# A change to a kernel

A Trainium2 kernel in raw Bass. Each change is traced through the code before it is run; then its result is given, and at the end why.

## The inputs

The reference program's inputs, by name, type and shape:

~~~text
x: float32 [6250, 128]
src: int32 [200000]
dst: int32 [200000]
edge_attr_2: float32 [200000, 2]
L0_gnn_W1: float32 [258, 128]
L0_gnn_b1: float32 [128]
L0_gnn_gamma: float32 [128]
L0_gnn_beta: float32 [128]
L0_gnn_W2: float32 [128, 128]
L0_gnn_b2: float32 [128]
L1_gnn_W0: float32 [128, 128]
L1_gnn_b0: float32 [128]
L1_gnn_W1: float32 [128, 128]
L1_gnn_b1: float32 [128]
L1_gnn_W2: float32 [128, 128]
L1_gnn_b2: float32 [128]
~~~

## The kernel

This version passes the check below. Parts that the changes do not touch are left out, as marked.

~~~python
import concourse.bass as bass
from concourse import mybir
from contextlib import ExitStack
F32 = mybir.dt.float32
I32 = mybir.dt.int32
BF16 = mybir.dt.bfloat16
U16 = mybir.dt.uint16
ALU = mybir.AluOpType
ACT = mybir.ActivationFunctionType
AX = mybir.AxisListType.X
NODES, EDGES, D, P = 6250, 200000, 128, 128
B = -(-NODES // P)
# ... lines 13 to 35 left out
def general_path(nc, sem, t, out):
# ... lines 37 to 41 left out
    with ctx:
# ... lines 43 to 89 left out
        stat = sb("stat", [P, 4])
# ... lines 91 to 132 left out
        def node_pass(name, loads, transposed, weights, compute, stores, rows_last=P, before=None):
# ... lines 134 to 146 left out
            def vector(eng, chain):
                base = chain.at
                with eng.Fori(0, NODE_TILES) as i:
# ... lines 150 to 154 left out
                    if transposed is not None:
                        nc.vector.memset(stat[:, 3:4], 0.0).then_inc(ready, 1)
# ... lines 157 to 160 left out
                    nc.vector.memset(stat[:, 3:4], 0.0).then_inc(done, 1)
# ... lines 162 to 183 left out
        def inverse_root(c, name, i, to, of, t):
            before = roots[name]
            nc.vector.memset(stat[:, 3:4], 0.0).then_inc(root_asked, 1)
# ... lines 187 to 213 left out
        def edge_pass(name, key, src_rows=None, dst_rows=None, compute=None, sum_to=None, all_sum=False, after=None):
# ... lines 215 to 250 left out
            def vector(eng, chain):
                base, steps = chain.at, (compute.steps if compute else 0) + (8 if sum_to is not None else 0)
                with eng.Fori(0, EDGE_TILES) as i:
# ... lines 254 to 270 left out
                    nc.vector.memset(stat[:, 3:4], 0.0).then_inc(formed, 1)
# ... lines 272 to 276 left out
                    else:
                        nc.vector.memset(stat[:, 2:3], 0.0).then_inc(updated, 1)
                        eng.wait_ge(updated, i + 1)
                chain.at = base + EDGE_TILES * steps
                if after:
                    eng.wait_ge(products, EDGE_TILES + 1)
                    after(chain)
# ... lines 284 to 330 left out
        edge_pass("mean", None, p_table, q_table, hidden, all_sum=True, after=take_mean)
# ... lines 332 to 345 left out
        def signal_mean(eng, c):
            nc.vector.memset(stat[:, 3:4], 0.0).then_inc(mean_taken, 1)
        programs["vector"].append(signal_mean)
        programs["tensor"].append(lambda eng: eng.wait_ge(mean_taken, 1))
        edge_pass("var", None, p_table, q_table, squares, all_sum=True, after=take_scale)
# ... lines 351 to 359 left out
        def first_norm(c):
# ... lines 361 to 366 left out
            layer_norm(c, nb[:, :], na[:, :], n_out[:, :], stat, "first")
        root_service("first", root[:, 0:1], stat[:, 1:2], NODE_TILES)
# ... lines 369 to 391 left out
        def last_norm(c):
# ... lines 393 to 395 left out
            layer_norm(c, nb[:, :], na[:, :], n_out[:, :], stat, "last")
        root_service("last", root[:, 0:1], stat[:, 1:2], NODE_TILES)
# ... lines 398 to 421 left out
def build(nc, t, out):
# ... lines 423 to 429 left out
    with outer:
# ... lines 431 to 435 left out
        V = nc.vector
# ... lines 437 to 445 left out
        S = {n: sem(n) for n in """src_in attr_in const_in weights_in xT_in dv dve_start pe_start ints_done fields_done attr_hi rec_out proj_ready p_done q_done hi res mid low
             hot_ready base_ready based orank_ready prod_ready prod_used cells_ready turned rows_ready hsd_ready hsd_used t_read
             pa_ready a_ready a_final y_ready r_ready pool_step gq_ready deg_out fits_ready pf_in q3_in phase1""".split()}
# ... lines 449 to 481 left out
        p3 = sb("p3", [P, B, 3, D], BF16)
# ... lines 483 to 487 left out
        with early:
# ... lines 489 to 505 left out
            with one:
# ... lines 507 to 514 left out
                p3_raw = p3[:].rearrange("p b m d -> p (b m d)")
# ... lines 516 to 526 left out
                abuf = [in_ring.take(B * P).rearrange("p (b d) -> p b d", b=B) for u in range(2)]
# ... lines 528 to 541 left out
                r_in = [in_x1f.take(D) for u in range(2)]
                ra, rb, rc, pool_a, pool_b, pool_c = (in_x1f.take(D) for _ in range(6))
                w1 = sb("w1", [P, 2, D]); wrep = sb("wrep", [P, D]); wa = sb("wa", [P, 2, D])
# ... lines 545 to 550 left out
                tt = [sb(f"tt{u}", [P, 2]) for u in range(2)]; into = [sb(f"into{u}", [P, 1]) for u in range(2)]
# ... lines 552 to 556 left out
                pA = [ps(f"pA{u}", [P, 512]) for u in range(2)]; pY = [ps(f"pY{u}", [P, 512]) for u in range(2)]
                pX = ps("pX", [P, 512])
                loads = [(w1[:], t["w1"][0:2 * D, :].rearrange("(a p) d -> p a d", a=2)), (wrep[:], t["wrep"]), (masks[:], t["masks"]),
                         (wa[:, 0, :], t["w1"][2 * D:2 * D + 1, :].to_broadcast([P, D])), (wa[:, 1, :], t["w1"][2 * D + 1:2 * D + 2, :].to_broadcast([P, D])),
# ... lines 561 to 568 left out
                def sp_1(sp):
# ... lines 570 to 581 left out
                    def load_rec(c, u):
                        col = offs[0:1, bass.ds(c, 1)] if not isinstance(c, int) else offs[0:1, c:c + 1]
# ... lines 584 to 595 left out
                    def step(s, m, par, bkt, h_, a_, y_, st_):
                        if isinstance(s, int) and s == B:
# ... lines 598 to 600 left out
                        if bkt and not (isinstance(s, int) and (s == 0 or s == B - 1)):
                            put(sp, S["prod_ready"], s)
                            load_rec(s + 1, 1 - par)
                        if y_:
                            if not (isinstance(s, int) and s < 5):
                                put(sp, S["gq_ready"], s - 4)
                            rows = slice((s - 3) * P, (s - 2) * P) if isinstance(s, int) else bass.ds((s - 3) * P, P)
                            sp.dma_start(qp[1 - par], pq_dram[:, rows, :].rearrange("a p d -> p a d")).then_inc(qp_in[1 - par], 16)
                        if h_:
                            one = slice(s - 1, s) if isinstance(s, int) else bass.ds(s - 1, 1)
                            put(sp, S["rows_ready"], s)
                            sp.dma_start(lrow_dram[:, :, one, :].rearrange("b f c s -> b f (c s)"), rows_t[1 - par][0:B, 0:2, :]).then_inc(rows_out[1 - par], 16)
                            for j in range(3):
                                sp.dma_start(arow_dram[:, 6 * j:6 * j + 6, one, :].rearrange("b f c s -> b f (c s)"), rows_t[1 - par][0:B, 2:8, :]).then_inc(rows_out[1 - par], 16)
                        if a_:
                            two = slice(s - 2, s - 1) if isinstance(s, int) else bass.ds(s - 2, 1)
                            put(sp, S["a_final"], s - 1)
                            sp.dma_start(at_dram[two].rearrange("a p b d -> (a p) (b d)"), abuf[par].rearrange("p b d -> p (b d)")).then_inc(a_out[par], 16)
                    drive(sp, step)
                    for u in range(2):
                        sp.wait_ge(rows_out[u], 64 * ((B + 1 - u) // 2))
                        sp.wait_ge(a_out[u], 16 * ((B + 1 - u) // 2))
                    sp.wait_ge(S["t_read"], B + 1)
                    sp.dma_start(deg_dram.rearrange("a (b p) -> p (a b)", p=P), deg_all[:], allow_slow_non_contiguous=True).then_inc(S["deg_out"], 16)
                    sp.wait_ge(S["deg_out"], 16)
                def pool_1(pool):
                    def step(s, m, par, bkt, h_, a_, y_, st_):
                        if a_:
                            diagonal = abuf[par][:, s - 2:s - 1, :] if isinstance(s, int) else abuf[par][:, bass.ds(s - 2, 1), :]
                            put(pool, S["a_ready"], s * 13 - 13)
                            nc.gpsimd.tensor_tensor(diagonal, diagonal, identb[:].unsqueeze(1), ALU.add).then_inc(S["a_final"], 1)
                        if st_:
                            P_, Q_, R_ = qp[par][:, 0, :], qp[par][:, 1, :], r_in[par]
                            times = s - 3
                            pool.wait_ge(S["r_ready"], times)
                            nc.gpsimd.tensor_tensor(pool_a, R_, P_, ALU.subtract).then_inc(S["pool_step"], 1)
                            nc.gpsimd.tensor_scalar(pool_b, Q_, into[par][:, 0:1], None, ALU.mult).then_inc(S["pool_step"], 1)
                            pool.wait_ge(S["pool_step"], times * 5 - 3)
                            nc.gpsimd.tensor_tensor(gq, pool_b, pool_a, ALU.add).then_inc(S["pool_step"], 1)
                            pool.wait_ge(S["pool_step"], times * 5 - 2)
                            nc.gpsimd.tensor_tensor(pool_c, gq, pool_a, ALU.add).then_inc(S["pool_step"], 1)
                            nc.gpsimd.tensor_tensor(acc[:, 0:D], acc[:, 0:D], gq, ALU.add)
                            pool.wait_ge(S["pool_step"], times * 5 - 1)
                            nc.gpsimd.tensor_tensor(pool_b, pool_c, Q_, ALU.mult).then_inc(S["pool_step"], 1)
                            pool.wait_ge(S["pool_step"], times * 5)
                            nc.gpsimd.tensor_tensor(acc[:, D:2 * D], acc[:, D:2 * D], pool_b, ALU.add).then_inc(S["gq_ready"], 1)
                            pool.wait_ge(S["gq_ready"], times)
                    pool.wait_ge(S["const_in"], 16 * len(consts))
                    drive(pool, step)
                def pe_1(pe):
                    pe.wait_ge(S["dve_start"], COUNTED)
                    nc.tensor.matmul(pbk[:, 0:B], onesb[:], count_b[:], start=True, stop=True).then_inc(S["pe_start"], 1)
                    pe.wait_ge(S["dve_start"], WEIGHTS)
                    pe.wait_ge(S["xT_in"], 16)
                    def project(g, par, need):
                        if need:
                            pe.wait_ge(S["p_done"], need)
                            pe.wait_ge(S["q_done"], need)
                        for w, bank in ((0, pA[par]), (1, pY[par])):
                            for k in range(in_group[g]):
                                last = nc.tensor.matmul(bank[:, k * P:(k + 1) * P], xT[:, (g * 4 + k) * P:(g * 4 + k + 1) * P], w1[:, w, :], start=True, stop=True)
                        last.then_inc(S["proj_ready"], 1)
                    for g in range(13):
                        project(g, g % 2, g - 1 if g >= 2 else 0)
                    pe.wait_ge(S["dve_start"], QUAD)
                    nc.tensor.matmul(pbk[:, 64:67], ones_f[:], a2[:], start=True, stop=True).then_inc(S["pe_start"], 1)
                    def neighbours(s, par, half):
                        c, u = s - 2, par
                        for g in range(*HALVES[half]):
                            n = c * 13 + g
                            bank = pA[(g + u) % 2]
                            if not (isinstance(s, int) and n < 2):
                                pe.wait_ge(S["a_ready"], n - 1)
                            for k, b in enumerate(group(g)):
                                at = b - 4 * HALVES[half][0]
                                last = nc.tensor.matmul(bank[:, k * P:(k + 1) * P], hs[half][:, at // 2, :, at % 2], hd[half][:, at // 2, :, at % 2], start=True, stop=True)
                            last.then_inc(S["pa_ready"], 1)
                            for b in group(g):
                                at = b - 4 * HALVES[half][0]
                                nc.tensor.matmul(pS[:, b * 7:(b + 1) * 7], hs[half][:, at // 2, :, at % 2], cells[u][:, 2:9, b], start=False, stop=False)
                                last = nc.tensor.matmul(pX[:, 0:7], hd[half][:, at // 2, :, at % 2], cells[u][:, 2:9, b], start=b == 0, stop=b == B - 1)
                            if g == HALVES[half][1] - 1:
                                last.then_inc(S["hsd_used"], 1)
# ... lines 684 to 690 stand in the diff
                        if a_:
                            pe.wait_ge(S["hsd_ready"], (s - 2) * 2 + (half + 1))
                            if half == 0 and not (isinstance(s, int) and s < 3):
                                pe.wait_ge(S["t_read"], s - 2)
                        groups = neighbours(s, par, half) if a_ else range(*HALVES[half])
                        for g in groups:
                            if y_:
                                if g == 0:
                                    pe.wait_ge(S["a_final"], s - 2)
                                    if not (isinstance(s, int) and s < 5):
                                        pe.wait_ge(S["r_ready"], s - 4)
                                y_group(s, par, g)
                    def step(s, m, par, bkt, h_, a_, y_, st_):
                        if bkt:
                            pe.wait_ge(S["hot_ready"], s + 1)
                            if not (isinstance(s, int) and s == 0):
                                pe.wait_ge(S["cells_ready"], s)
                            for i in range(TPB):
                                last = nc.tensor.matmul(pbk[:, BASE:BASE + B], upper[:], hot_p[:, i // 2, :, i % 2], start=i == 0, stop=i == TPB - 1)
                            last.then_inc(S["base_ready"], 1)
                        if h_:
                            pe.wait_ge(S["cells_ready"], s)
                            if not (isinstance(s, int) and s < 2):
                                pe.wait_ge(S["rows_ready"], s - 1)
                            pe.nop(nofuse=True)
                            for f in range(8):
                                last = nc.tensor.transpose(ptr[0:B, f * P:(f + 1) * P], cells[1 - par][:, f, 0:B], identb[:])
                            last.then_inc(S["turned"], 1)
                        both(s, par, 0, a_, y_)
                        both(s, par, 1, a_, y_)
                        if bkt:
                            pe.wait_ge(S["prod_ready"], s + 1)
                            pe.wait_ge(S["orank_ready"], s + 1)
                            for i in range(TPB):
                                last = nc.tensor.matmul(pbk[:, 0:8 * B], orank[:, i // 2, :, i % 2], prod[:, :, i // 2, :, i % 2], start=i == 0, stop=i == TPB - 1)
                            last.then_inc(S["prod_used"], 1)
                    nc.tensor.matmul(pS[:, 0:B * 7], onesb[:], zerob[:], start=True, stop=False)
                    drive(pe, step)
                    nc.tensor.matmul(pS[:, 0:B * 7], onesb[:], zerob[:], start=False, stop=True).then_inc(S["pe_start"], 1)
                    pe.wait_ge(S["dve_start"], PLACED)
                    nc.tensor.matmul(pbk[:, 0:1], ones_f[:], placed[:], start=True, stop=True).then_inc(S["pe_start"], 1)
                def act_1(act):
                    act.dma_start(xT, t["xT"]).then_inc(S["xT_in"], 16)
                    act.wait_ge(S["attr_in"], 16)
                    nc.scalar.activation(recw[:, 4:6, :], attr_f, ACT.Copy).then_inc(S["attr_hi"], 1)
                    act.wait_ge(S["dve_start"], CLEARED)
                    for n, (f, of) in enumerate(((0, src_b), (2, src_i), (1, dst_b), (3, dst_i))):
                        act.wait_ge(S["ints_done"], n + 1)
                        nc.scalar.activation(recw[:, f, :], of, ACT.Identity, bias=(zero_col if f == 1 else one_col)[:, 0:1]).then_inc(S["fields_done"], 1)
                    act.wait_ge(S["dve_start"], ATTR_LEFT)
                    nc.scalar.activation(recw[:, 6:8, :], attr_r, ACT.Copy).then_inc(S["fields_done"], 1)
                    act.wait_ge(S["dve_start"], P3_FREE)
                    for g in range(14):
                        if g < 13:
                            w, u = in_group[g], g % 2
                            act.wait_ge(S["proj_ready"], g + 1)
                            if g >= 2:
                                act.wait_ge(proj_out[u], 48 * (g // 2))
                            nc.scalar.activation(qst[u][:, 0:w, :], pY[u][:, 0:w * P].rearrange("p (b d) -> p b d", d=D), ACT.Copy).then_inc(S["q_done"], 1)
                            act.wait_ge(S["p_done"], g + 1)
                            nc.scalar.activation(p3[:, 4 * g:4 * g + w, 0, :], pst[u][:, 0:w, :], ACT.Copy).then_inc(S["hi"], 1)
                            act.wait_ge(S["q_done"], g + 1)
                            nc.scalar.activation(q3st[u][:, 0:w, 0, :], qst[u][:, 0:w, :], ACT.Copy).then_inc(S["hi"], 1)
                        if g >= 1:
                            w, u = in_group[g - 1], (g - 1) % 2
                            act.wait_ge(S["res"], 2 * g - 1)
                            nc.scalar.activation(p3[:, 4 * g - 4:4 * g - 4 + w, 1, :], rp[u][:, 0:w, :], ACT.Copy).then_inc(S["mid"], 1)
                            act.wait_ge(S["res"], 2 * g)
                            nc.scalar.activation(q3st[u][:, 0:w, 1, :], rq[u][:, 0:w, :], ACT.Copy).then_inc(S["mid"], 1)
                    def evacuate(s, m, par):
                        c, u = s - 2, par
                        if not (isinstance(s, int) and s < 4):
                            act.wait_ge(a_out[u], 16 * (m - 1))
                            act.wait_ge(S["y_ready"], s - 3)
                        for g in range(13):
                            w = len(group(g))
                            act.wait_ge(S["pa_ready"], c * 13 + (g + 1))
                            nc.scalar.activation(abuf[u][:, 4 * g:4 * g + w, :], pA[(g + u) % 2][:, 0:w * P].rearrange("p (b d) -> p b d", d=P), ACT.Copy).then_inc(S["a_ready"], 1)
                    def step(s, m, par, bkt, h_, a_, y_, st_):
                        if bkt:
                            act.wait_ge(S["base_ready"], s + 1)
                            nc.scalar.activation(base_2[:], pbk[:, BASE:BASE + B].unsqueeze(2).to_broadcast([P, B, 2]), ACT.Copy).then_inc(S["based"], 1)
                        if h_:
                            act.wait_ge(S["turned"], s)
                            if not (isinstance(s, int) and s < 3):
                                act.wait_ge(rows_out[1 - par], 64 * (m - (1 - par)))
                            nc.scalar.activation(rows_t[1 - par][0:B, :, :].rearrange("p f s -> p (f s)"), ptr[0:B, :], ACT.Copy).then_inc(S["rows_ready"], 1)
                        if a_:
                            evacuate(s, m, par)
                        if bkt:
                            act.wait_ge(S["prod_used"], s + 1)
                            if not (isinstance(s, int) and s < 2):
# ... lines 783 to 785 left out
                            nc.scalar.activation(lo_all[:, :, s:s + 1] if isinstance(s, int) else lo_all[:, :, bass.ds(s, 1)], got[:, 0:1, :].rearrange("p f b -> p b f"), ACT.Copy)
                            nc.scalar.activation(cells[par][:, 0:8, 0:B], got, ACT.Copy).then_inc(S["cells_ready"], 1)
                    drive(act, step)
                def dve_1(dve):
# ... lines 790 to 808 left out
                    V.tensor_scalar(dst_i, dst_i, P - 1, None, ALU.bitwise_and).then_inc(S["ints_done"], 1)
                    dve.wait_ge(S["const_in"], 16 * len(consts))
                    pairs = [P, B, SAMP // 2, 2]
                    link(V.tensor_tensor(samp_lt, samp_b[:].rearrange("p (g u) -> p g u", u=2).unsqueeze(1).to_broadcast(pairs), iota_blk[:].unsqueeze(2).to_broadcast(pairs), ALU.is_lt))
                    link(V.tensor_reduce(out=count[:], in_=samp_lt.rearrange("p k g u -> p k (g u)"), op=ALU.add, axis=AX))
                    V.tensor_copy(count_b[:], count[:]).then_inc(S["dve_start"], 1)
                    dve.wait_ge(S["attr_in"], 16)
                    dve.wait_ge(S["attr_hi"], 1)
                    V.tensor_tensor(attr_r, attr_f, recw[:, 4:6, :], ALU.subtract).then_inc(S["dve_start"], 1)
                    dve.wait_ge(S["weights_in"], 16 * len(loads))
                    dve.wait_ge(S["pe_start"], TOTALED)
                    link(V.tensor_scalar(offs_f[:], pbk[0:1, 0:B], 1.0, 0.0, ALU.subtract, ALU.max))
                    V.tensor_scalar(offs[:], offs_f[:], float(SAMP_STEP), None, ALU.mult).then_inc(S["dve_start"], 1)
                    link(V.tensor_scalar(sgn[:], vec[:, 1, :], 0.0, 2.0, ALU.is_ge, ALU.mult))
                    link(V.tensor_scalar(sgn[:], sgn[:], -1.0, None, ALU.add))
                    both_sgn = sgn[:].unsqueeze(1).to_broadcast([P, 2, D])
                    link(V.tensor_tensor(w1[:], w1[:], both_sgn, ALU.mult))
                    link(V.tensor_tensor(vec[:, 0, :], vec[:, 0, :], sgn[:], ALU.mult))
                    V.memset(dummy[:], 0.0).then_inc(S["dve_start"], 1)
                    link(V.tensor_tensor(wa[:], wa[:], both_sgn, ALU.mult))
                    link(V.tensor_tensor(wrep[:], wrep[:], sgn[:], ALU.mult))
                    link(V.scalar_tensor_tensor(out=cf[0:3, 0:D], in0=cf[0:3, 0:D], scalar=2.0, in1=sgn[0:3, :], op0=ALU.mult, op1=ALU.mult))
                    link(V.memset(cf[0:1, D:2 * D], 1.0))
                    dve.wait_ge(S["fields_done"], 5)
                    V.tensor_tensor(recw[:, 8:10, :], attr_r, recw[:, 6:8, :], ALU.subtract).then_inc(S["fields_done"], 1)
                    V.memset(dummy[:], 0.0).then_inc(S["dve_start"], 1)
                    wb, wr = [ra.bitcast(BF16)[:, u * D:(u + 1) * D] for u in range(2)] + [rb.bitcast(BF16)[:, 0:D]], (rc, pool_a)
                    link(V.tensor_copy(wb[0], wrep[:]))
                    link(V.tensor_tensor(wr[0], wrep[:], wb[0], ALU.subtract))
                    link(V.tensor_copy(wb[1], wr[0]))
                    link(V.tensor_tensor(wr[1], wr[0], wb[1], ALU.subtract))
                    link(V.tensor_copy(wb[2], wr[1]))
                    link(V.tensor_scalar(wr[0], wb[0], masks[:, 0:1], None, ALU.mult))
                    link(V.scalar_tensor_tensor(out=wr[1], in0=wb[1], scalar=masks[:, 1:2], in1=wr[0], op0=ALU.mult, op1=ALU.add))
                    link(V.scalar_tensor_tensor(out=wv[:], in0=wb[2], scalar=masks[:, 2:3], in1=wr[1], op0=ALU.mult, op1=ALU.add))
                    for i in range(15):
                        if 0 <= i - 2:
                            g, w, u = i - 2, in_group[i - 2], (i - 2) % 2
                            dve.wait_ge(S["mid"], 2 * g + 1)
                            V.tensor_tensor(p3[:, 4 * g:4 * g + w, 2, :], rp[u][:, 0:w, :], p3[:, 4 * g:4 * g + w, 1, :], ALU.subtract).then_inc(S["low"], 1)
                            dve.wait_ge(S["mid"], 2 * g + 2)
                            V.tensor_tensor(q3st[u][:, 0:w, 2, :], rq[u][:, 0:w, :], q3st[u][:, 0:w, 1, :], ALU.subtract).then_inc(S["low"], 1)
                        if i < 13:
                            w, u = in_group[i], i % 2
                            dve.wait_ge(S["proj_ready"], i + 1)
                            if i >= 2:
                                dve.wait_ge(proj_out[u], 48 * (i // 2))
                            V.tensor_tensor(pst[u][:, 0:w, :], pA[u][:, 0:w * P].rearrange("p (b d) -> p b d", d=D), vec[:, 0:1, :].to_broadcast([P, w, D]), ALU.add).then_inc(S["p_done"], 1)
                        if 0 <= i - 1 < 13:
                            g, w, u = i - 1, in_group[i - 1], (i - 1) % 2
                            dve.wait_ge(S["hi"], 2 * g + 1)
                            V.tensor_tensor(rp[u][:, 0:w, :], pst[u][:, 0:w, :], p3[:, 4 * g:4 * g + w, 0, :], ALU.subtract).then_inc(S["res"], 1)
                            dve.wait_ge(S["hi"], 2 * g + 2)
                            V.tensor_tensor(rq[u][:, 0:w, :], qst[u][:, 0:w, :], q3st[u][:, 0:w, 0, :], ALU.subtract).then_inc(S["res"], 1)
                    dve.wait_ge(S["low"], 26)
                    dve.wait_ge(S["fields_done"], 6)
                    for j, (x_, y_) in enumerate(((0, 0), (0, 1), (1, 1))):
                        link(V.tensor_tensor(attr_p, attr_f[:, x_, :], attr_f[:, y_, :], ALU.mult))
                        link(V.tensor_reduce(out=a2[:, j:j + 1], in_=attr_p, op=ALU.add, axis=AX))
                    V.memset(dummy[:], 0.0).then_inc(S["dve_start"], 1)
                    dve.wait_ge(S["pe_start"], QUAD_SUMMED)
                    link(V.tensor_copy(a2_all[:], pbk[:, 64:67]))
                    link(V.tensor_scalar(a2_all[:, 1:2], a2_all[:, 1:2], 2.0, None, ALU.mult))
                    link(V.tensor_scalar(ra, wa[:, 0, :], a2_all[:, 0:1], None, ALU.mult))
                    link(V.scalar_tensor_tensor(out=rb, in0=wa[:, 1, :], scalar=a2_all[:, 1:2], in1=ra, op0=ALU.mult, op1=ALU.add))
                    link(V.tensor_tensor(ra, rb, wa[:, 0, :], ALU.mult))
                    link(V.tensor_scalar(rb, wa[:, 1, :], a2_all[:, 2:3], None, ALU.mult))
                    link(V.tensor_tensor(rc, rb, wa[:, 1, :], ALU.mult))
                    link(V.tensor_tensor(quad[:], ra, rc, ALU.add))
                    dve.wait_ge(S["rec_out"], 16)
                    dve.wait_ge(proj_out[0], 48 * 7)
                    dve.wait_ge(proj_out[1], 48 * 6)
                    def one_hot(to, of, pairs_):
                        dims = [P, pairs_, P, 2]
                        return V.tensor_tensor(to, iota_lo[:].unsqueeze(1).to_broadcast(dims), of.unsqueeze(2).to_broadcast(dims), ALU.is_equal)
                    def slot_hots(s, par, half):
                        c, u = s - 1, 1 - par
                        dve.wait_ge(S["cells_ready"], s)
                        if not (isinstance(s, int) and s < 2):
                            dve.wait_ge(S["hsd_used"], c * 2 + (half - 1))
# ... lines 889 to 895 stand in the diff
                        def mark(ins):
                            done[0] += 1
                            ins.then_inc(S["dv"], 1)
                            return done[0]
                        def after(n):
                            dve.wait_ge(S["dv"], base + n)
                        last_r = [0]
                        Y_ = pY[u]
                        def product(f):
                            dims = [P, TG, B, 2]
                            return V.tensor_tensor(prod[:, f, :, :, :], hot_p, rec[u][:, 2 + f, :].rearrange("p (g u) -> p g u", u=2).unsqueeze(2).to_broadcast(dims), ALU.mult)
                        def stat(k):
                            times = s - 3
# ... lines 909 to 934 stand in the diff
                            dve.wait_ge(rec_in[u], 16 * (m + 1))
                            block = iota_c[:, s:s + 1] if isinstance(s, int) else iota_c[:, bass.ds(s, 1)]
                            V.scalar_tensor_tensor(out=key[:], in0=rec[u][:, 1, :], scalar=block, in1=rec[u][:, 0, :], op0=ALU.is_equal, op1=ALU.mult)
                            twice = lambda f: rec[u][:, f, :].unsqueeze(2).to_broadcast([P, TPB, 2])
                            keyed = mark(V.scalar_tensor_tensor(out=key_2[:], in0=twice(1), scalar=block, in1=twice(0), op0=ALU.is_equal, op1=ALU.mult))
                            after(keyed)
                            pairs = key[:].rearrange("p (g u) -> p g u", u=2).unsqueeze(2)
                            dims = [P, TG, B, 2]
                            V.tensor_tensor(hot_p, iota_blk[:].unsqueeze(1).to_broadcast(dims), pairs.to_broadcast(dims), ALU.is_equal).then_inc(S["hot_ready"], 1)
                            dims = [P, TG, TPB, 2]
                            same = mark(V.tensor_tensor(sel[:, :, B:SEL, :], key_2[:].unsqueeze(1).to_broadcast(dims), pairs.to_broadcast(dims), ALU.is_equal))
                            dve.wait_ge(S["hot_ready"], s + 1)
                            if not (isinstance(s, int) and s == 0):
                                dve.wait_ge(S["prod_used"], s)
                            for f in range(4):
                                product(f)
                            after(same)
                            counted = mark(V.tensor_tensor(sel[:, :, B:SEL, :], sel[:, :, B:SEL, :], earlier, ALU.mult))
                            for f in range(4, 8):
                                last = product(f)
                            last.then_inc(S["prod_ready"], 1)
                            dve.wait_ge(S["based"], s + 1)
                            selected = mark(V.tensor_tensor(sel[:, :, 0:B, :], hot_p, base_2[:].unsqueeze(1).to_broadcast([P, TG, B, 2]), ALU.mult))
                            if st_:
                                stat(0)
                            after(counted)
                            after(selected)
                            first = mark(V.tensor_tensor(sel[:, :, 0:41, :], sel[:, :, 0:41, :], sel[:, :, 42:83, :], ALU.add))
                            if st_:
# ... lines 964 to 982 stand in the diff
                        if a_:
                            edge_totals()
                        if h_:
                            slot_hots(s, par, 1)
                        if isinstance(s, int):
                            n1[0] += done[0]
                            loop_base[0] = n1[0]
                        else:
                            assert done[0] == LINKS
                            n1[0] = loop_base[0] + LINKS * LOOPED
                    loop_base = [0]
                    drive(dve, step)
                    V.tensor_scalar(deg_all[:], in_degree[:], 1.0, None, ALU.add).then_inc(S["t_read"], 1)
                    dve.wait_ge(S["pe_start"], CLOSED)
                    link(V.tensor_reduce(out=placed[:], in_=counts[:, :, 6], op=ALU.add, axis=AX))
                    V.memset(dummy[:], 0.0).then_inc(S["dve_start"], 1)
                    dve.wait_ge(S["pe_start"], ALL_PLACED)
                    V.tensor_scalar(fits[:], pbk[:, 0:1], float(EDGES) - 0.5, None, ALU.is_gt).then_inc(S["fits_ready"], 1)
                    dve.wait_ge(S["fits_ready"], 1)
                phase_one = (sp_1, pool_1, pe_1, act_1, dve_1)
            two = ExitStack()
            with two:
                sb, ps = mk(two)
                T = [prod_raw[:, k * 24 * P:k * 24 * P + 2 * QCELLS[k] * P].rearrange("p (f s) -> p f s", f=2) for k in range(4)]
                ring_h = ring_f[:, B * 130:B * 130 + BW * P // 2].bitcast(BF16)
                PAIRS = (6, 6, 6, 7)
                hotf = [ring_h[:, k * 12 * P:(k * 12 + 2 * PAIRS[k]) * P].rearrange("p (g l u) -> p g l u", l=P, u=2) for k in range(4)]
                res = [ring_f[:, B * 130 + BW * P // 2 + u * 512:B * 130 + BW * P // 2 + min(u * 512 + 512, 2176)].rearrange("p (c d) -> p c d", d=D) for u in range(5)]
                x1_free = x1_f[:, X1_FREE:]
                zb = [x1_free[:, u * 768:min(u * 768 + 768, 3264)].bitcast(BF16).rearrange("p (c m d) -> p c m d", m=3, d=D) for u in range(5)]
                at_rows = [x1_free[:, 3264 + u * GR * P // 2:3264 + (u + 1) * GR * P // 2].bitcast(BF16).rearrange("p (g s) -> p g s", g=GR) for u in range(2)]
                mom = sb("mom", [P, B, 3]); xs = sb("xs", [4, 2 * D])
                psq = [sb(f"psq{u}", [P, 7, D]) for u in range(2)]
                wvb = sb("wvb", [P, 4, D], BF16); neg_g = sb("neg_g", [P, D]); bt = [sb(f"bt{u}", [P, D]) for u in range(4)]
                nb = [sb(f"nb{u}", [P, D], BF16) for u in range(3)]
                ph = [ps(f"ph{u}", [P, 512]) for u in range(4)]
                pSum = [ps(f"pSum{u}", [P, 512]) for u in range(2)]
                banks = [ph[u][:, :] for u in range(4)] + [pS[:, 0:P]]
                st = ps("st", [P, 512])
                def which(g):
                    return 4 if g == 12 else g % 4
                def users(b, g):
                    return b * 13 + (0 if g == 12 else g - 4 if g < 4 else g - 3)
                def bank_free(eng, s, b, g):
                    if not (isinstance(b, int) and b == 0 and (g < 4 or g == 12)):
                        eng.wait_ge(s, users(b, g))
                def each_block(eng, one_block, unroll):
                    one_block(0, 0, 0)
                    with eng.Fori(0, (B - 1) // unroll) as k:
                        for h in range(unroll):
                            one_block(k * unroll + (1 + h), k * (unroll // 2) + (1 + h) // 2, (1 + h) % 2)
                def sp_2(sp):
                    sp.wait_ge(S["rows_set"], 1)
                    def attributes(b, u):
                        rows = arow_dram[b:b + 1] if isinstance(b, int) else arow_dram[bass.ds(b, 1)]
                        for k in range(4):
                            n = 13 if k == 0 else 12
                            sp.dma_start(at_rows[u][32 * k:32 * k + AR, 0:n, :], rows.rearrange("a f (g k) s -> k (a f) g s", k=4)[k][:, 0:n, :]).then_inc(attr_rows[u], 16)
                    def quarter(b, k):
                        c0 = 4 * QUARTERS[k][0]
                        rows = lrow_dram[b:b + 1] if isinstance(b, int) else lrow_dram[bass.ds(b, 1)]
                        sp.dma_start(T[k], rows[:, :, c0:c0 + QCELLS[k], :].rearrange("a f c s -> a f (c s)").to_broadcast([P, 2, QCELLS[k] * P])).then_inc(t_in[k], 16)
                    attributes(0, 0)
                    sp.wait_ge(S["square_used"], 7)
                    for k in range(4):
                        quarter(0, k)
                    with sp.Fori(0, (B - 1) // 2) as i:
                        for h in range(2):
                            b = i * 2 + h
                            put(sp, S["mm_done"], b * 13 + 1)
                            attributes(b + 1, 1 - h)
                            for k in range(4):
                                put(sp, S["mm_done"], b * 13 + QUARTERS[k][1])
                                quarter(b + 1, k)
                def pool_2(pool):
                    pool.wait_ge(S["rows_set"], 1)
                def pe_2(pe):
                    pe.wait_ge(S["moments_in"], 1)
                    pe.wait_ge(S["pf_in"], 16)
                    for i in range(7):
# ... lines 1063 to 1073 left out
                    def hidden(b, m, u, g):
# ... lines 1075 to 1083 left out
                        for k, c in enumerate(group(g)):
                            nc.tensor.matmul(bank[:, k * P:(k + 1) * P], at_rows[u][:, g, :], wvb[:, k, :], start=True, stop=False)
                            at = (c - 4 * QUARTERS[q][0]) * P
                            p_b = p3[:, b:b + 1, :, :] if isinstance(b, int) else p3[:, bass.ds(b, 1), :, :]
                            for m3 in range(3):
                                nc.tensor.matmul(bank[:, k * P:(k + 1) * P], T[q][:, 0, at:at + P], p_b[:, :, m3, :].rearrange("p a d -> p (a d)"), start=False, stop=False)
                            for m3 in range(3):
                                last = nc.tensor.matmul(bank[:, k * P:(k + 1) * P], T[q][:, 1, at:at + P], q3[:, c, m3, :], start=False, stop=m3 == 2)
                        last.then_inc(S["mm_done"], 1)
                    def sums(b, u, g):
# ... lines 1094 to 1098 left out
                        if g == 0 and not (isinstance(b, int) and b < 2):
# ... lines 1100 to 1105 left out
                    def one_block(b, m, u):
                        for g in range(13):
# ... lines 1108 to 1110 left out
                            elif not (isinstance(b, int) and b == 0):
# ... lines 1112 to 1115 left out
                def act_2(act):
# ... lines 1117 to 1128 left out
                    def one_block(b, m, u):
                        for g in range(13):
# ... lines 1131 to 1136 left out
                            elif not (isinstance(b, int) and b == 0):
# ... lines 1138 to 1140 left out
                def dve_2(dve):
# ... lines 1142 to 1187 left out
                    def quarter(b, k):
                        dve.wait_ge(t_in[k], b * 16 + 16)
                        V.tensor_scalar(T[k], T[k], pid1[:, 0:1], None, ALU.is_equal).then_inc(S["t_ready"], 1)
                        if not (isinstance(b, int) and b == 0):
# ... lines 1192 to 1194 left out
                        own = lo_all[:, b:b + 1, cols] if isinstance(b, int) else lo_all[:, bass.ds(b, 1), cols]
# ... lines 1196 to 1205 left out
                    def take_sum(b, u):
                        dve.wait_ge(S["sum_done"], b * 13 + 13)
                        to = s_all[:, b:b + 1, 0:D] if isinstance(b, int) else s_all[:, bass.ds(b, 1), 0:D]
                        V.tensor_reduce(out=to.rearrange("p a d -> p (a d)"), in_=pSum[u][:, 0:3 * D].rearrange("p (m d) -> p d m", m=3), op=ALU.add, axis=AX).then_inc(S["sum_taken"], 1)
                    def one_block(b, u, last):
                        for g in range(13):
# ... lines 1212 to 1214 left out
                            elif not (isinstance(b, int) and b == 0):
                                low(b - 1, 12)
                            if g == 3 and not (isinstance(b, int) and b == 0):
                                quarter(b, 3)
                            if g == 4 and not (isinstance(b, int) and b == 0):
# ... lines 1220 to 1234 left out
        with three:
            sb, ps = mk(three)
            dinv_row = sb("dinv_row", [P, ROWS]); dinv_col = sb("dinv_col", [P, B]); dc = [sb(f"dc{u}", [P, B]) for u in range(2)]; dr = [sb(f"dr{u}", [B, P]) for u in range(3)]
            g3 = [p3, sb("g3_1", [P, B, 3, D], BF16)]
# ... lines 1239 to 1274 left out
            def pe_3(pe):
# ... lines 1276 to 1312 left out
                def strip(c, j, par, w, has_tail):
                    n = j + 13 * c
                    pe.wait_ge(S["y_taken"], n + 1)
                    for i in range(7):
                        pe.wait_ge(a_in[i], (n + 1) * 16)
                        for m in range(7):
                            for k in range(3):
                                last = nc.tensor.matmul(py[par][:, 0:w], g3[c % 2][:, 7 * i + m, k, :], ring[i][:, 0:w // P, m, :],
# ... lines 1321 to 1369 left out
            def dve_3(dve):
# ... lines 1371 to 1463 left out
                def post(c, j, par, nb):
# ... lines 1465 to 1474 left out
                    V.tensor_tensor(yt[:, 0:w], py[par][:, 0:w], dinv_row[:, bass.ds(j * 512, w)], ALU.mult).then_inc(S["yt_ready"], 1)
# ... lines 1476 to 1574 left out
~~~

## The check

Each version is built for the chip and then run in the instruction-level simulator with its race detector on. The run must end, and the outputs must be finite and agree with the reference within bounds. A version can fail by a data race, a semaphore race, a deadlock, NaN or inf, wrong values, a read of memory that it has not written, or a refusal by the build. The simulator fills memory that was never written with NaN and refuses most reads of bytes that still belong to an earlier tile. The race detector takes semaphore waits and drains, with what follows from them, as order. Queue order serves between TensorE's matmuls and transposes, except in the row-tile case below; on another engine it does not order a compute instruction's write after an earlier compute instruction's read, whatever the distance. It also counts as data races, when nothing orders them, two engines on one PSUM bank and 32-partition quadrant, reads included; two matmuls from different row tiles of one tiling mode into one bank and quadrant; and two Pool instructions in which different Q7 cores both read or both write the same 16 partitions, the cores being counted from each operand's start partition. A wait on an engine's compute instruction covers its earlier compute instructions. Most reads of SBUF or PSUM bytes last written under another tensor's name are refused, padding included.

## Change 1, to the kernel above

~~~diff
--- before.py
+++ after.py
@@ -684,7 +684,8 @@
                             yield g
                     def y_group(s, par, g):
                         for b in group(g):
-                            last = nc.tensor.matmul(pY[1 - par][:, 0:3 * D], abuf[1 - par][:, b, :], p3[:, b, :, :].rearrange("p m d -> p (m d)"), start=b == 0, stop=b == B - 1)
+                            for m3 in range(3):
+                                last = nc.tensor.matmul(pY[1 - par][:, 0:D], abuf[1 - par][:, b, :], p3[:, b, m3, :], start=b == m3 == 0, stop=b == B - 1 and m3 == 2)
                         if g == 12:
                             last.then_inc(S["y_ready"], 1)
                     def both(s, par, half, a_, y_):
@@ -889,7 +890,7 @@
                         cols = slice(4 * HALVES[half][0], 4 * HALVES[half][0] + 2 * HP[half])
                         one_hot(hs[half], cells[u][:, 0, cols].rearrange("p (g u) -> p g u", u=2), HP[half])
                         one_hot(hd[half], cells[u][:, 1, cols].rearrange("p (g u) -> p g u", u=2), HP[half]).then_inc(S["hsd_ready"], 1)
-                    LINKS = 11
+                    LINKS = 9
                     def step(s, m, par, bkt, h_, a_, y_, st_):
                         u = par
                         base, done = (n1[0] if isinstance(s, int) else s * LINKS + (loop_base[0] - FIRST * LINKS)), [0]
@@ -909,26 +910,24 @@
                             if k == 0:
                                 dve.wait_ge(S["y_ready"], times)
                                 dve.wait_ge(S["t_read"], times)
+                                if not (isinstance(s, int) and s < 5):
+                                    dve.wait_ge(S["r_ready"], s - 4)
                                 last_r[0] = mark(V.scalar_tensor_tensor(out=ra, in0=wa[:, 0, :], scalar=tt[u][:, 0:1], in1=Y_[:, 0:D], op0=ALU.mult, op1=ALU.add))
                             if k == 1:
-                                after(last_r[0])
-                                last_r[0] = mark(V.scalar_tensor_tensor(out=rb, in0=wa[:, 1, :], scalar=tt[u][:, 1:2], in1=ra, op0=ALU.mult, op1=ALU.add))
-                            if k == 2:
-                                after(last_r[0])
-                                last_r[0] = mark(V.tensor_tensor(rc, rb, Y_[:, D:2 * D], ALU.add))
-                            if k == 3:
                                 after(last_r[0])
                                 dve.wait_ge(qp_in[u], 16 * (m - 1))
                                 if not (isinstance(s, int) and s < 6):
                                     dve.wait_ge(S["gq_ready"], s - 5)
                                 here = in_degree[:, s - 4:s - 3] if isinstance(s, int) else in_degree[:, bass.ds(s - 4, 1)]
-                                V.tensor_tensor(r_in[u], rc, Y_[:, 2 * D:3 * D], ALU.add)
+                                V.scalar_tensor_tensor(out=r_in[u], in0=wa[:, 1, :], scalar=tt[u][:, 1:2], in1=ra, op0=ALU.mult, op1=ALU.add)
                                 V.tensor_copy(into[u][:], here).then_inc(S["r_ready"], 1)
                         def edge_totals():
                             b = s - 2
                             T_ = pX[:, 0:7]
                             here = in_degree[:, b:b + 1] if isinstance(s, int) else in_degree[:, bass.ds(b, 1)]
                             dve.wait_ge(S["hsd_used"], s * 2 - 2)
+                            if st_:
+                                dve.wait_ge(S["r_ready"], s - 3)
                             V.tensor_reduce(out=tt[u][:, 0:2], in_=T_[:, 0:6].rearrange("p (i c) -> p c i", c=2), op=ALU.add, axis=AX)
                             V.tensor_copy(here, T_[:, 6:7]).then_inc(S["t_read"], 1)
                         if bkt:
@@ -964,19 +963,15 @@
                                 stat(1)
                             after(first)
                             second = mark(V.tensor_tensor(sel[:, :, 0:21, :], sel[:, :, 0:21, :], sel[:, :, 21:42, :], ALU.add))
-                            if st_:
-                                stat(2)
                             after(second)
                             third = mark(V.tensor_tensor(sel[:, :, 0:10, :], sel[:, :, 0:10, :], sel[:, :, 11:21, :], ALU.add))
-                            if st_:
-                                stat(3)
                             after(third)
                             with nc.allow_low_precision(reason="whole numbers, and a rank up to 128 is exact"):
                                 ranked = mark(V.tensor_reduce(out=rank[:].rearrange("p (g u) -> p g u", u=2), in_=sel[:, :, 0:11, :].rearrange("p g k u -> p g u k"), op=ALU.add, axis=AX))
                             after(ranked)
                             one_hot(orank, rank[:].rearrange("p (g u) -> p g u", u=2), TG).then_inc(S["orank_ready"], 1)
                         elif st_:
-                            for k in range(4):
+                            for k in range(2):
                                 stat(k)
                         if h_:
                             slot_hots(s, par, 0)
~~~

### Trace

1. Hunks in order.
 - `y_group`: one 3*D-wide matmul per block b becomes three D-wide ones into `pY[1 - par][:, 0:D]`, with new start/stop flags.
 - `LINKS` goes from 11 to 9.
 - `stat(0)` gains a wait on `r_ready` for `s - 4`. The old `stat(1)` (rb) and `stat(2)` (rc) go. The old `stat(3)` becomes `stat(1)`, and writes `r_in[u]` from `wa[:, 1, :]`, `tt[u][:, 1:2]` and `ra`.
 - `edge_totals` gains a wait on `r_ready` for `s - 3` under `st_`.
 - The calls `stat(2)` and `stat(3)` go, and `range(4)` becomes `range(2)`.

2. Accumulation flags. `start=b == m3 == 0` chains to b == m3 and m3 == 0, true only for (0,0). Stop is true only for (48,2), since B = ceil(6250/128) = 49. The calls run b = 0..48 across g = 0..12, each with m3 = 0,1,2, giving 147 matmuls. Does the first clear enough? By the Trainium skill's PSUM page, a start matmul clears the whole 2 KiB bank on the quadrants it writes, and later ones overwrite or add by bit. M is 128, so (0,0) overwrites columns 0..127, sets their bits, and 146 matmuls add. Interleaved matmuls go to `pA`, `pS` and `pX`. `pY` and `pA` tensors are 512 fp32 each, a full bank, so no foreign start clears this group.

3. Operands. `p3` is [P, B, 3, D] BF16, so `p3[:, b, m3, :]` is [128,128] with unit step. The stationary operand `abuf[1 - par][:, b, :]` is unchanged. Output is 128 fp32 columns, inside one bank. `last` at g == 12 is (48,2), so `y_ready` still rises once per step. TensorE completes matmuls in order, so it covers the other 146.

4. Mathematics. Before: r = wa0*tt0 + Y0 + wa1*tt1 + Y1 + Y2. After: bank = Y0+Y1+Y2, ra = wa0*tt0 + bank, r = wa1*tt1 + ra. The sum is equal. Could rounding matter? The mid and low parts now add into a larger fp32 partial sum, costing rounding near 1e-7 relative per addition. The bounds are not printed; a loss at fp32 rounding level is small against ordinary bounds. No printed stat step reads `Y_[:, D:3 * D]` any more, so unwritten columns are not read.

5. Link count. Marks in a full step: keyed, same, counted, selected, ra, first, second, third, ranked. That is 9. The old count with rb and rc was 11, matching the old constant. `assert done[0] == LINKS` holds, and base in the loop is `s * 9 + loop_base - FIRST * 9`, consistent with `n1[0]` afterwards. `slot_hots` and `edge_totals` mark nothing. Peeled steps use `n1[0]` directly.

6. `ra`: is its rewrite ordered after the earlier read? Step s writes ra in `stat(0)`, while the reader is `r_in` in `stat(1)` of step s-1. The latter is followed by `tensor_copy(into)` incrementing `r_ready`. First st_ step is s = 4 (times = 1), leaving `r_ready` = 1. At s = 5 the new wait is for 1; at s = 20 for 16, the value left by step 19; at the last, s = 52, for 48. A wait on the copy covers the earlier `r_in` operation. At s = 4 no stat has read ra, and the earlier uses (`quad`) went through `link`.

7. Read after write of ra: `after(last_r[0])` opens `stat(1)`, so the skill's warning that the VectorE DRAIN does not make such a read safe is met by a semaphore. In the bkt path, first is marked between them, yet last_r keeps ra's own number.

8. `tt[u]`: `stat` at step s reads block s-4's totals and `edge_totals` at step s writes block s-2 into the same u. Formerly rb's read of `tt[u]` was covered by the removed rc wait. Is it open now? The new wait for `s - 3` on `r_ready` stands before the reduce; at s = 4 it is 1, given by the same step's `stat(1)`. It comes after the stats in both the bkt and `elif st_` paths, so it is met. For s < 4 no stat has read tt. RAW: `t_read` reached s-3 after step s-2 (step 2 gives 1), and `stat(0)` waits `times` = s-3.

9. `pY` bank between engines. PE at step 3 writes pY[0] and gives `y_ready` 1; DVE at step 4 waits 1 and reads pY[0]. PE at step 5 writes pY[0] after `r_ready` >= 1. The only PSUM read is now in `stat(0)`, before that increment. At step s in the middle, PE writes pY[1-par] after `r_ready` >= s-4, which is the stat of step s-1. No collision.

10. `r_in[u]` and `into[u]` against Pool. The previous use is at step s-2, times s-5; `gq_ready` >= s-5 stands at s >= 6, before the write. Pool reads R_ early in its step, ahead of the final increment, and its inner `pool_step` waits cover that. Same-engine rewriting is ordered by the wait of step 6.

11. Deadlock through earlier waits? `qp_in` and `gq_ready` waits now precede second and third instead of following them. Between the old and new places DVE signals only `dv`. The qp load for step s is issued by SP in step s-1, needing `prod_ready` s-1 from DVE step s-2 and `gq_ready` s-5. PE, Pool and ACT prerequisites lie in earlier DVE steps. The two new DVE waits look only at its own already issued increments. No cycle.

12. The sel chain. Removed calls stood between `after(first)`/`after(second)` and their users, which keep their own waits: second after first, third after second, ranked after third. No sel hazard depended on rb or rc. `rb` and `rc` were only written in the loop after setup; dropping them leaves no reader.

13. New operand legality: `scalar_tensor_tensor` with two SBUF inputs over 128 partitions, both starting at partition 0, and an fp32 [P,1] scalar. `wa` and `ra` are written before this operation reads them. `r_ready` has one incrementer, DVE, so no ambiguous wait arises.

14. Weighing. No fault follows. The riskiest new accesses are the rewrite of `ra`, closed by the `r_ready` wait for `s - 4`, and the rewrite of `tt[u]`, closed by `dve.wait_ge(S["r_ready"], s - 3)`. The residual doubt is rounding against bounds not printed. The forecast is a pass.

Verdict before the run: it passes the check (chance of passing: 90 in 100).

### Result

The version passed the check. It also gave the right result on a Trainium2 chip.

## Why change 1 passed

A near version failed with a data race:

~~~text
RaceCondition: Single-core race (core 0)
WRITE(tt1) without proper synchronization with prior op READ(tt1) which is DVE instruction #1478, but this WRITE is only synchronized with DVE instructions through #1477.
Prior Instruction I-18729 : DVE TensorScalarPtr wait:S[gq_ready]>=44 out=[dt.float32@x1_set+4045:[[6272, 128], [1, 128]]] in=[dt.float32@wa_set+128:[[256, 128], [1, 128]], dt.float32@tt1_set+1:[[2, 128], [1, 1]], dt.float32@x1_set+4173:[[6272, 128], [1, 128]]] op0=AluOpType.mult reverse0=False op1=AluOpType.add reverse1=False apply_transpose=False is_tensor_scalar_addr=False is_scalar_tensor_tensor=True is_tensor_tensor_scan=False negate_second_output=False 
[cut]
~~~

From that version to this one:

~~~diff
--- before.py
+++ after.py
@@ -911,4 +911,6 @@
                                 dve.wait_ge(S["y_ready"], times)
                                 dve.wait_ge(S["t_read"], times)
+                                if not (isinstance(s, int) and s < 5):
+                                    dve.wait_ge(S["r_ready"], s - 4)
                                 last_r[0] = mark(V.scalar_tensor_tensor(out=ra, in0=wa[:, 0, :], scalar=tt[u][:, 0:1], in1=Y_[:, 0:D], op0=ALU.mult, op1=ALU.add))
                             if k == 1:
@@ -925,4 +927,6 @@
                             here = in_degree[:, b:b + 1] if isinstance(s, int) else in_degree[:, bass.ds(b, 1)]
                             dve.wait_ge(S["hsd_used"], s * 2 - 2)
+                            if st_:
+                                dve.wait_ge(S["r_ready"], s - 3)
                             V.tensor_reduce(out=tt[u][:, 0:2], in_=T_[:, 0:6].rearrange("p (i c) -> p c i", c=2), op=ALU.add, axis=AX)
                             V.tensor_copy(here, T_[:, 6:7]).then_inc(S["t_read"], 1)
~~~

The change removes the `rb`/`rc` steps. In the old `stat(2)`, `after(last_r[0])` waited for `rb`, the last reader of `tt[u][:, 1:2]`, before `edge_totals` rewrote `tt[u]`. Now the `r_in[u]` operation is that reader, and no `after` follows it within `stat`.

While `bkt` holds, the rank chain still covers it: `second` is issued after `stat(1)`, and `after(second)` covers earlier DVE instructions by the check's rule. In the `elif st_` branch no such wait exists.

The near version's message fits. Its prior instruction carries `S[gq_ready]>=44`, so s - 5 = 44 and s = 49, the first step without a bucket. It reads `tt1`. It is DVE #1478, and synchronization reached only #1477, likely the `ra` operation covered by `after(last_r[0])`. The cut message does not print the writer; it is likely step 49's `tensor_reduce` into `tt[u]`.

In this version `dve.wait_ge(S["r_ready"], s - 3)` stands before that reduce. At s = 49 it asks for 46, the increment of the `into` copy issued directly after the reader. The other added wait, `s - 4` in `stat(0)`, keeps the rewrite of `ra` behind the previous step's `r_in` read; no run isolates it.

The deciding rule is the check's: queue order on VectorE does not order a write after an earlier read.

The trace in hindsight. Step 8 decided it: it names the `tt[u]` rewrite, the removed cover and the `s - 3` wait that closes it. It does not say that steps with a bucket were covered by the rank chain, so that the exposure begins at s = 49.

Two statements in step 12 are false. The first is "`rb` and `rc` were only written in the loop". The old loop also read them: `rc` was formed from `rb`, and `r_in[u]` from `rc`. The conclusion that no reader remains is correct. The second is that the removed calls stood between `after(first)`/`after(second)` and their users. `stat(2)` stood between `second` and `after(second)`, and `stat(3)` between `third` and `after(third)`. The conclusion that the sel chain keeps its own waits is correct.

Recounts hold: 49 * 3 = 147 matmuls, 9 marks, and `r_ready` waits of 1, 16 and 48 at s = 5, 20 and 52. The pass settles the rounding doubt of step 4 for the tested data. Step 6 relied on `link`, whose body is left out.

To carry over. When a change shortens a chain of VectorE operations, find the last reader of each reused scratch buffer and check that a wait covers it before the next write, separately in the peeled steps whose branch lacks the other chain's waits.
